# A change to a kernel

A Trainium2 kernel in Tile for eight cores. Each change is traced through the code before it is run; then its result is given, and at the end why.

## The reference

~~~python
import numpy as np
import jax
import jax.numpy as jnp
def _softmax(x, axis=-1):
    return jax.nn.softmax(x, axis=axis)
def _gelu(x):
    return jax.nn.gelu(x, approximate=True)
def _silu(x):
    return jax.nn.silu(x)
def _sigmoid(x):
    return jax.nn.sigmoid(x)
def _layernorm(x, axis=-1, eps=1e-05):
    m = jnp.mean(x, axis=axis, keepdims=True)
    v = jnp.var(x, axis=axis, keepdims=True)
    return (x - m) / jnp.sqrt(v + eps)
def _scatter_add(tgt, idx, src, axis=0):
    return tgt.at[idx].add(src)
def _segment_sum(src, seg, n):
    return jax.ops.segment_sum(src, seg, n)
kernel_name = 'mk_seq_preln_d1_jaxref_r8_7f64cf'
def setup_float32(seed: int=0):
    np.random.seed(seed)
    _w = jnp.asarray
    def _L0_attn_setup():
        import jax, jax.numpy as jnp
        import numpy as np
        B, S, D, H = (2, 256, 256, 16)
        HD = D // H
        def _alibi_slopes(num_heads):
            ratio = 2.0 ** (-8.0 / num_heads)
            return ratio ** jnp.arange(1, num_heads + 1, dtype=jnp.float32)
        key = jax.random.key(0)
        ks = jax.random.split(key, 9)
        sd = 1.0 / np.sqrt(D)
        inp = {'x': jax.random.normal(ks[0], (B, S, D), dtype=jnp.float32)}
        for i, name in enumerate(['Wq', 'Wk', 'Wv', 'Wo']):
            inp[name] = jax.random.normal(ks[1 + i], (D, D), dtype=jnp.float32) * sd
        for i, name in enumerate(['bq', 'bk', 'bv', 'bo']):
            inp[name] = jax.random.normal(ks[5 + i], (D,), dtype=jnp.float32) * 0.02
        return inp
    _L0_attn_in = _L0_attn_setup()
    def _L0_ffn_setup():
        import jax, jax.numpy as jnp
        import numpy as np
        EPS = 1e-08
        def _quantize(w):
            gamma = jnp.mean(jnp.abs(w))
            return jnp.clip(jnp.round(w / (gamma + EPS)), -1.0, 1.0)
        def _bitlinear(x, w):
            return jnp.matmul(x, _quantize(w).T)
        key = jax.random.key(0)
        k1, k2, k3, k4 = jax.random.split(key, 4)
        d, h = (256, 704)
        x = jax.random.normal(k1, (4, 256, d), dtype=jnp.float32)
        w1 = jax.random.normal(k2, (h, d), dtype=jnp.float32)
        w2 = jax.random.normal(k3, (h, d), dtype=jnp.float32)
        w3 = jax.random.normal(k4, (d, h), dtype=jnp.float32)
        return {'x': x, 'w1': w1, 'w2': w2, 'w3': w3}
    _L0_ffn_in = _L0_ffn_setup()
    _d = {'L0_attn_x': _L0_attn_in['x'], 'L0_attn_Wq': _L0_attn_in['Wq'], 'L0_attn_bq': _L0_attn_in['bq'], 'L0_attn_Wk': _L0_attn_in['Wk'], 'L0_attn_bk': _L0_attn_in['bk'], 'L0_attn_Wv': _L0_attn_in['Wv'], 'L0_attn_bv': _L0_attn_in['bv'], 'L0_attn_Wo': _L0_attn_in['Wo'], 'L0_attn_bo': _L0_attn_in['bo'], 'L0_ffn_w1': _L0_ffn_in['w1'], 'L0_ffn_w2': _L0_ffn_in['w2'], 'L0_ffn_w3': _L0_ffn_in['w3']}
    _x0 = _d['L0_attn_x']
    _d['L0_attn_x'] = jax.random.normal(jax.random.fold_in(jax.random.key(0), 1), (1, 2048, 256), dtype=_x0.dtype)
    del _x0
    return _d
def reference_float32(L0_attn_x, L0_attn_Wq, L0_attn_bq, L0_attn_Wk, L0_attn_bk, L0_attn_Wv, L0_attn_bv, L0_attn_Wo, L0_attn_bo, L0_ffn_w1, L0_ffn_w2, L0_ffn_w3):
    def _L0_attn_ref(x, Wq, bq, Wk, bk, Wv, bv, Wo, bo):
        import jax, jax.numpy as jnp
        import numpy as np
        B, S, D, H = (2, 256, 256, 16)
        HD = D // H
        def _alibi_slopes(num_heads):
            ratio = 2.0 ** (-8.0 / num_heads)
            return ratio ** jnp.arange(1, num_heads + 1, dtype=jnp.float32)
        b, s, d = x.shape
        def proj(W, bias):
            return (x @ W + bias).reshape(b, s, H, HD).transpose(0, 2, 1, 3)
        q, k, v = (proj(Wq, bq), proj(Wk, bk), proj(Wv, bv))
        scores = jnp.einsum('bhqd,bhkd->bhqk', q, k) / jnp.sqrt(jnp.float32(HD))
        distances = jnp.arange(1 - s, 1, dtype=jnp.float32)
        bias = _alibi_slopes(H)[None, :, None, None] * distances[None, None, None, :]
        scores = scores + bias
        causal = jnp.tril(jnp.ones((s, s), dtype=bool))[None, None]
        scores = jnp.where(causal, scores, jnp.finfo(scores.dtype).min)
        attn = jax.nn.softmax(scores, axis=-1)
        ctx = jnp.einsum('bhqk,bhkd->bhqd', attn, v)
        ctx = ctx.transpose(0, 2, 1, 3).reshape(b, s, d)
        return ctx @ Wo + bo
    def _L0_ffn_ref(x, w1, w2, w3):
        import jax, jax.numpy as jnp
        import numpy as np
        EPS = 1e-08
        def _quantize(w):
            gamma = jnp.mean(jnp.abs(w))
            return jnp.clip(jnp.round(w / (gamma + EPS)), -1.0, 1.0)
        def _bitlinear(x, w):
            return jnp.matmul(x, _quantize(w).T)
        x1 = _bitlinear(x, w1)
        x2 = _bitlinear(x, w2)
        hidden = jax.nn.sigmoid(x1) * x2
        return _bitlinear(hidden, w3)
    x = L0_attn_x
    x = x + _L0_attn_ref(_layernorm(x, axis=-1), L0_attn_Wq, L0_attn_bq, L0_attn_Wk, L0_attn_bk, L0_attn_Wv, L0_attn_bv, L0_attn_Wo, L0_attn_bo)
    x = x + _L0_ffn_ref(_layernorm(x, axis=-1), L0_ffn_w1, L0_ffn_w2, L0_ffn_w3)
    return x
_drawn_inputs = setup_float32
def setup_float32(seed=0):
    import zlib
    import numpy as np
    out = dict(_drawn_inputs(seed))
    spreads = {}
    factors = {'L0_attn_bq': 6.572, 'L0_attn_bk': 8.0}
    for name, (base, spread) in spreads.items():
        noise = np.random.default_rng([zlib.crc32(name.encode()), seed]).standard_normal(out[name].shape)
        drawn = base * np.exp(spread * noise) if base else spread * noise
        out[name] = jnp.asarray(drawn.astype(out[name].dtype))
    for name, factor in factors.items():
        out[name] = (out[name] * factor).astype(out[name].dtype)
    return out
def setup_inputs():
    return {k: jnp.asarray(v).astype(jnp.bfloat16) for k, v in setup_float32(0).items()}
def reference(**inputs):
    out = reference_float32(**{k: v.astype(jnp.float32) for k, v in inputs.items()})
    return jax.tree.map(lambda v: v.astype(jnp.bfloat16), out)
~~~

## The kernel

This version passes the check below. Parts that the changes do not touch are left out, as marked.

~~~python
import contextlib
import numpy as np
import ml_dtypes
import concourse.bass as bass
from concourse import mybir
BF = mybir.dt.bfloat16
F32 = mybir.dt.float32
I32 = mybir.dt.int32
ALU = mybir.AluOpType
ACTF = mybir.ActivationFunctionType
AX = mybir.AxisListType
S, D, H, HD = 2048, 256, 16, 16
NCH, CH = 4, 512
# ... lines 14 to 24 stand in the diff
GROUPS = [list(range(8))]
def input_shard_spec():
    return {}
def _split_bf16(v, n):
    out = []
    r = np.asarray(v, np.float64)
    for _ in range(n):
        a = r.astype(ml_dtypes.bfloat16)
        out.append(a)
        r = r - a.astype(np.float64)
    return out
def _tables():
    j = np.arange(S)
    aug = np.zeros((8, 2, 2, 32, S), ml_dtypes.bfloat16)
    for e in (16, 17):
        aug[:, 0, :, e] = 128 * (j // 128)
        aug[:, 0, :, e + 2] = j % 128
    aug[:, 0, :, 20:23] = 1.0
    for c in range(8):
        for h in range(2):
# ... lines 45 to 47 left out
            aug[c, 1, h, 16] = aug[c, 1, h, 18] = shi
            aug[c, 1, h, 17] = aug[c, 1, h, 19] = slo
            for k, part in enumerate(_split_bf16(-su * j - SHIFT, 3)):
                aug[c, 1, h, 20 + k] = part
    p = np.arange(128)
    tri = np.where(p[:, None] > p[None, :], -1e30, 0.0)
    return aug.reshape(8, 128, S), np.concatenate([np.eye(128), p[:, None] <= p[None, :], tri], 1).astype(ml_dtypes.bfloat16)
class _Task:
    __slots__ = ("eng", "dur", "deps", "fn", "prio", "alloc", "uses", "end", "idx")
class _Sched:
# ... lines 58 to 63 left out
    def add(self, eng, dur, fn, deps=(), prio=0.0, alloc=(), uses=()):
        t = _Task()
        t.eng, t.dur, t.fn, t.prio = eng, dur, fn, prio
        t.deps = [d if isinstance(d, tuple) else (d, None) for d in deps]
        t.alloc, t.uses, t.end, t.idx = list(alloc), [a[1] for a in alloc] + list(uses), None, len(self.tasks)
        for u in t.uses:
            self.users.setdefault(u, []).append(t)
        self.tasks.append(t)
        return t
# ... lines 73 to 94 left out
    def run(self):
        left = list(self.tasks)
        log = []
        while left:
# ... lines 99 to 104 left out
            eng = min(best, key=lambda k: min(e for e, _ in best[k]))
# ... lines 106 to 123 left out
def _layer_with_row_max(tc, ins, out, cst_d, srow_d):
# ... lines 125 to 127 left out
    with contextlib.ExitStack() as st:
        con = st.enter_context(tc.tile_pool(name="s_con", bufs=1))
        wk = st.enter_context(tc.tile_pool(name="s_wk", bufs=2))
        pbig = st.enter_context(tc.psum_pool(name="s_big", bufs=1))
        psm = st.enter_context(tc.psum_pool(name="s_sm", bufs=2))
        def ct(shape, dt, name):
            return con.tile(shape, dt, name=name)
# ... lines 135 to 137 left out
        ident, tri = cst[:, 0:128], cst[:, 128:256]
        ones = ct([128, 128], BF, "s_ones")
# ... lines 140 to 146 left out
        def layernorm(src, dst):
            stt = wk.tile([128, 6], F32, name="s_stt")
            mv = wk.tile([128, 2], F32, name="s_mv")
# ... lines 150 to 155 left out
        def transposed(src, dst):
            tp = psm.tile([128, 2, 128], BF, name="s_tp", tag="s")
# ... lines 158 to 166 left out
        with tc.For_i(0, H) as h:
# ... lines 168 to 195 left out
            for t in range(NT):
                n = 128 * (t + 1)
                sc = pbig.tile([128, S], F32, name="s_sc", tag="b")
# ... lines 199 to 207 left out
                pr = wk.tile([128, S], BF, name="s_pr")
                nc.scalar.activation(pr[:, 0:n], sc[:, 0:n], ACTF.Exp, bias=mx[:, 1:2])
                pT = wk.tile([128, S], BF, name="s_pT")
                for a in range(0, t + 1, 4):
                    m = min(4, t + 1 - a)
                    tp = psm.tile([128, 512], BF, name="s_tq", tag="s")
# ... lines 214 to 216 left out
                cx = psm.tile([128, 17], F32, name="s_cx", tag="s")
                for kb in range(t + 1):
                    nc.tensor.matmul(cx[:], lhsT=pT[:, 128 * kb:128 * kb + 128], rhs=v[:, kb], start=(kb == 0), stop=(kb == t))
                rz = wk.tile([128, 1], F32, name="s_rz")
                nc.vector.reciprocal(out=rz[:], in_=cx[:, 16:17])
                nc.vector.tensor_scalar(out=ctx[:, t, bass.ds(h * 16, 16)], in0=cx[:, 0:16], scalar1=rz[:], scalar2=None, op0=ALU.mult)
        wst = ct([128, 2, D], BF, "s_wo")
        nc.sync.dma_start(out=wst[:], in_=ins["L0_attn_Wo"].rearrange("(k p) d -> p k d", k=2))
        bo = ct([1, D], BF, "s_bo")
# ... lines 226 to 228 left out
        for i, n in enumerate(("w1", "w2", "w3")):
            P, A, B = (88, 8, D) if i < 2 else (128, 2, FF)
# ... lines 231 to 244 left out
            if i < 2:
                for a in range(8):
                    tp = psm.tile([128, 2, 88], BF, name="s_tw", tag="s")
# ... lines 248 to 250 left out
            else:
                for m in range(6):
                    pp = 128 if m < 5 else 64
                    tp = psm.tile([128, 2, 128], BF, name="s_t3", tag="s")
# ... lines 255 to 257 left out
        for t in range(NT):
# ... lines 259 to 262 left out
            po = psm.tile([128, D], F32, name="s_po", tag="s")
# ... lines 264 to 289 left out
def kernel(tc, ins, outs):
# ... lines 291 to 298 left out
    def own(ap):
        return ap[bass.ds(pid, 1)].squeeze(0)
# ... lines 301 to 303 left out
    with contextlib.ExitStack() as st:
        con = st.enter_context(tc.tile_pool(name="con", bufs=1))
        wk = st.enter_context(tc.tile_pool(name="wk", bufs=2))
        pP = st.enter_context(tc.tile_pool(name="pP", bufs=5))
        psc = st.enter_context(tc.psum_pool(name="psc", bufs=3))
        pctx = st.enter_context(tc.psum_pool(name="pctx", bufs=1))
        pm = st.enter_context(tc.psum_pool(name="pm", bufs=1))
        def ct(shape, dt, name):
            return con.tile(shape, dt, name=name)
        xg = [ct([128, 2, 512], BF, f"xg{c}") for c in range(2)]
        xg2 = ct([128, 2, 2, 512], BF, "xg2")
        gsum = ct([1, 8, 4], F32, "gsum")
        w12g = ct([128, 8, 2, 2, 88], BF, "w12g")
        w3g = ct([128, 8, 6, 32], BF, "w3g")
        gcnt = ct([1, 8, 4], F32, "gcnt")
        cA = ct([128, 2, 128], BF, "cA")
        cB = [ct([128, 2, 64], BF, f"cB{c}") for c in range(2)]
        oA = ct([128, 8, D], BF, "oA")
        oB = [ct([64, 8, D], BF, f"oB{c}") for c in range(2)]
        shared = [t[:] for t in [xg[1], xg2, gsum, w12g, w3g, gcnt, cA, oA] + cB + oB]
        st.enter_context(tc.manual_schedule())
        cc = st.enter_context(tc.collective(replica_groups=GROUPS, sems=12, shared_outs=shared))
        sem = dict(zip(("x1", "x2", "ws", "w", "c0", "c1", "c2", "c3", "oA", "oB0", "oB1", "g"), cc.sems))
# ... lines 327 to 381 stand in the diff
        ones = ct([128, 128], BF, "ones")
        nc.gpsimd.memset(ones[:], 1.0)
        onesf = ct([128, 128], F32, "onesf")
        nc.gpsimd.memset(onesf[:], 1.0)
        wab = ct([128, 4], F32, "wab")
        nc.gpsimd.memset(wab[:], 0.0)
        KQ = [ct([128, CH], BF, f"KQ{c}") for c in range(NCH)]
        KR = [ct([128, CH], BF, f"KR{c}") for c in range(NCH)]
        QR = [ct([128, CH], BF, f"QR{c}") for c in range(NCH)]
        bcol = ct([128, 1], F32, "bcol")
        xnTo = [ct([128, 2, 2, 64], BF, f"xnTo{a}") for a in range(2)]
        xnt = [ct([128, D], BF, f"xn{a}") for a in range(2)]
        stt = ct([128, 6, 6], F32, "stt")
        mv = ct([128, 6, 2], F32, "mv")
        rs = ct([128, 6, 2], F32, "rs")
        xnl = ct([128, 4, D], BF, "xnl")
        nmr = ct([128, 4], F32, "nmr")
        def stats(i, src):
            P = src.shape[0]
            nc.vector.bn_stats(out=stt[0:P, i], in_=src)
            nc.vector.bn_aggr(out=mv[0:P, i], in_=stt[0:P, i])
        def rstd(a, b):
            P = 64 if a == 4 else 128
            nc.vector.tensor_scalar(out=rs[0:P, a:b, 0], in0=mv[0:P, a:b, 1], scalar1=1e-5, scalar2=None, op0=ALU.add)
            nc.gpsimd.tensor_tensor(out=rs[0:P, a:b, 1], in0=rs[0:P, a:b, 0], in1=mhalf[0:P, 0:b - a], op=ALU.pow)
        def apply(eng, i, src, dst):
            P = dst.shape[0]
            eng.tensor_scalar(out=dst, in0=src, scalar1=mv[0:P, i, 0:1], scalar2=rs[0:P, i, 1:2], op0=ALU.subtract, op1=ALU.mult)
        def nm(a, b):
            nc.vector.scalar_tensor_tensor(out=nmr[:, a:b], in0=mv[:, a:b, 0], scalar=-1.0, in1=rs[:, a:b, 1], op0=ALU.mult, op1=ALU.mult)
        def act_apply(t):
            nc.scalar.activation(xnl[:, t], xl[:, t], ACTF.Identity, bias=nmr[:, t:t + 1], scale=rs[:, t, 1:2])
        pkA = psc.tile([128, CA], F32, name="pkA", tag="sc")
        pkB = pm.tile([128, CH - CA], F32, name="pkB", tag="m")
        def ln_first():
# ... lines 417 to 464 stand in the diff
        for i in range(NWARM):
            nc.tensor.matmul(warm[:], lhsT=zz[:, 0:128], rhs=zz[:], start=True, stop=True)
        ln_first()
        sch = _Sched(FREE0, {"sc": 3, "m": 1, "cx": 1, "pt": 6})
        pool_of = {"sc": (psc, "sc"), "m": (pm, "m"), "cx": (pctx, "cx")}
        add = sch.add
        V, T, A, PO, SP = nc.vector, nc.tensor, nc.scalar, nc.gpsimd, nc.sync
        tl = {}
        def ps(key, pool, shape, dt, name):
            p, tag = pool_of[pool]
            tl[key] = p.tile(shape, dt, name=name, tag=tag)
            return tl[key]
        def later(f, *a, **k):
            return lambda: f(*a, **k)
        def send(deps, prio, dst, src, name, inc, **pat):
            def fn():
                for d_, s_ in zip(dst, src):
                    cc.remote_dma_broadcast_einops(d_, s_, remote_sem=sem[name], **pat)
                cc.wait_inc(sem[name], inc, acquire=acq)
# ... lines 484 to 507 stand in the diff
            return wkq[:, k].rearrange("p a b c -> p (a b c)")
        def proj1(dep, prio):
            def aug0():
                a_ = ps("p1a", "sc", [128, CA], F32, "p1a")
                T.matmul(a_[:], lhsT=ident, rhs=aug[1][:, 0:CA], start=True, stop=False)
            def mk(k):
                if k == 0:
                    ps("p1b", "m", [128, CH - CA], F32, "p1b")
                T.matmul(tl["p1a"][:], lhsT=wk2(k), rhs=xnT(1, k)[:, 0:CA], start=False, stop=(k == 1))
                T.matmul(tl["p1b"][:], lhsT=wk2(k), rhs=xnT(1, k)[:, CA:CH], start=(k == 0), stop=(k == 1))
            t0 = add("PE", 0.15, aug0, [dep], prio, alloc=[("sc", "p1a")])
            t1 = add("PE", 0.43, later(mk, 0), [t0, dep], prio, alloc=[("m", "p1b")], uses=["p1a"])
            t2 = add("PE", 0.43, later(mk, 1), [t1], prio, uses=["p1a", "p1b"])
            r = []
            for dst, rr in ((KQ[1], slice(0, 64)), (QR[1], slice(64, 128))):
                r.append(add("ACT", 0.3, lambda dst=dst, rr=rr: A.activation(dst[0:64, 0:CA], tl["p1a"][rr], ACTF.Identity, bias=bcol[rr]), [t2], prio, uses=["p1a"]))
                r.append(add("DVE", 0.46, lambda dst=dst, rr=rr: V.scalar_tensor_tensor(out=dst[0:64, CA:CH], in0=tl["p1b"][rr], scalar=bcol[rr], in1=aug[1][rr, CA:CH], op0=ALU.add, op1=ALU.add), [t2], prio, uses=["p1b"]))
            QK[1] = r
            for dst, rr, q in ((QR[1], slice(64, 128), QR1), (KR[1], slice(0, 64), KR1)):
                q.append(add("ACT", 0.3, lambda dst=dst, rr=rr: A.activation(dst[64:128, 0:CA], tl["p1a"][rr], ACTF.Identity, bias=bcol[rr]), r, prio + 0.5, uses=["p1a"]))
                q.append(add("DVE", 0.46, lambda dst=dst, rr=rr: V.scalar_tensor_tensor(out=dst[64:128, CA:CH], in0=tl["p1b"][rr], scalar=bcol[rr], in1=aug[1][rr, CA:CH], op0=ALU.add, op1=ALU.add), r, prio + 0.5, uses=["p1b"]))
        def proj(c, dep, prio):
            key = f"kq{c}"
            def mk(k):
                if k == 0:
                    ps(key, "m", [128, 512], F32, "psm")
# ... lines 534 to 540 stand in the diff
            QK[c] = r
        def proj_v(c, deps, prio):
            key = f"v{c}"
            def mk():
                pv = ps(key, "m", [128, 4, 32], F32, "pv")
                for t in range(4):
                    for k in range(2):
                        T.matmul(pv[:, t], lhsT=xnT(c, k)[:, 128 * t:128 * t + 128], rhs=wst[:, 2, k], start=(k == 0), stop=(k == 1))
            t = add("PE", 0.25, mk, deps, prio, alloc=[("m", key)])
            VV[c] = add("DVE", 0.2, lambda: V.tensor_copy(out=vaug[c][:, :, :, 0:16], in_=tl[key][:].rearrange("p t (h e) -> p t h e", h=2)), [t], prio, uses=[key])
        glist = []
        for c in range(NCH):
            banks = [[(h, kb, 0)] for kb in range(4 * c) for h in range(2)]
# ... lines 554 to 557 left out
            for i, g in enumerate(gs):
                glist.append((c, g, i == 0, i == len(gs) - 1))
# ... lines 560 to 563 left out
        E_, AV_, M_, CTX, LASTS = {}, {}, {}, {}, []
        def scores(gis):
            for gi in gis:
                c, g, _, _ = glist[gi]
                ps(("s", gi), "sc", [128, 2, 512], F32, "sc")
            for gi in gis:
                c, g, _, _ = glist[gi]
                sc = tl["s", gi]
                for b, pieces in enumerate(g):
                    off = 0
                    for (h, kb, q0) in pieces:
# ... lines 575 to 578 left out
                        pr = slice(32 * rg, 32 * rg + 32)
# ... lines 580 to 590 left out
        def av(gi):
            c, g, first, last = glist[gi]
            if first:
                ps(("cx", c), "cx", [128, 4, 2, 32], F32, "cx")
            cx = tl["cx", c]
# ... lines 596 to 602 left out
        def attention(c):
# ... lines 604 to 610 left out
            for gp in gps:
# ... lines 612 to 617 left out
                pr = gp[0] - 2.0
# ... lines 619 to 633 left out
        def normalise(c, dep, gi):
            pr = PRN[c]
            rz = rzall[:, c]
# ... lines 637 to 639 left out
            if cs is not None:
                dep = add("DVE", 0.21, lambda: V.tensor_copy(out=cs[:], in_=tl["cx", c][:, :, :, 0:17]), [dep], gi - 3.0, uses=[("cx", c)])
            else:
                u = [("cx", c)]
            def src():
                return cs if cs is not None else tl["cx", c]
            t1 = add("DVE", 0.12, lambda: V.reciprocal(out=rz, in_=src()[:, :, :, 16:17]), [dep], pr, uses=u)
            t2 = add("DVE", 0.2, lambda: V.tensor_tensor(out=cn[:], in0=src()[:, :, :, 0:16], in1=rz.broadcast_to([128, 4, 2, 16]), op=ALU.mult), [t1], pr, uses=u)
            key = f"ct{c}"
            pool = "m" if c < NCH - 1 else "sc"
            def tr():
                tp = ps(key, pool, [32, 512], BF, "tpc")
                for t in range(4):
                    T.transpose(tp[:, t * 128:(t + 1) * 128], cn[:, t].rearrange("p h e -> p (h e)"), ident)
            t3 = add("PE", 0.4, tr, [t2], pr, alloc=[(pool, key)])
            t4 = add("DVE", 0.33, lambda: V.tensor_copy(out=cT[c][:], in_=tl[key][:]), [t3], pr, uses=[key])
            dst = cA[:, :, 64 * (1 - c):64 * (2 - c)] if c < 2 else cB[c - 2][:]
            def fn():
                for h in range(2):
                    cc.remote_dma_broadcast_einops(dst[:, h], cT[c][16 * h:16 * h + 16], remote_sem=sem[f"c{c}"], rearrange="R p (S f) -> S (R p) f")
                cc.wait_inc(sem[f"c{c}"], 32, acquire=[dst])
# ... lines 661 to 677 left out
        def ffn_weights():
            sums = []
            for d_, s_, du in ((wa12[:], w12s[0:88].rearrange("p i d -> p (i d)"), 0.2), (wa3[:], w3s[:], 0.25)):
                sums.append(add("DVE", du, later(V.tensor_scalar, out=d_.bitcast(I16), in0=s_.bitcast(I16), scalar1=0x7FFF, scalar2=None, op0=ALU.bitwise_and), [TF], 2.0))
# ... lines 682 to 690 left out
            t = add("DVE", 0.07, lambda: V.tensor_copy(out=wab[:, 0:3], in_=tl["pa"][:, 0:3]), [t], 3.5, uses=["pa"])
            t = add("PE", 0.1, lambda: T.matmul(ps("p1", "m", [1, 4], F32, "ps1")[:], lhsT=onesf[:, 0:1], rhs=wab[:], start=True, stop=True), [t], 5.0, alloc=[("m", "p1")])
            ws = ct([1, 4], F32, "ws")
            t = add("DVE", 0.07, lambda: V.tensor_copy(out=ws[:], in_=tl["p1"][:]), [t], 5.0, uses=["p1"])
            t = send([t], 5.0, [gsum[:]], [ws[:]], "ws", 16, repeat="R p f -> S p R f")
            t = add("DVE", 0.1, lambda: V.tensor_reduce(out=gsr[:], in_=gsum[:].rearrange("p r f -> p f r"), axis=AX.X, op=ALU.add), [(t, W)], 8.0)
            t = add("PE", 0.1, lambda: T.matmul(ps("p2", "m", [128, 4], F32, "ps2")[:], lhsT=onesf[0:1, :], rhs=gsr[:], start=True, stop=True), [t], 8.0, alloc=[("m", "p2")])
            t = add("DVE", 0.07, lambda: V.tensor_scalar(out=wth[:, 0:3], in0=tl["p2"][:, 0:3], scalar1=1.0 / (FF * D), scalar2=1e-8, op0=ALU.mult, op1=ALU.add), [t], 8.0, uses=["p2"])
            t0 = add("DVE", 0.07, lambda: V.tensor_scalar(out=wth[:, 3:6], in0=wth[:, 0:3], scalar1=-0.5, scalar2=None, op0=ALU.mult), [t], 8.0)
            t = add("DVE", 0.07, lambda: V.tensor_scalar(out=wth[:, 0:3], in0=wth[:, 0:3], scalar1=0.5, scalar2=None, op0=ALU.mult), [t0], 8.0)
            q = []
            for i, s_, t_, d_, P, da, db in ((2, w3s[:], tmp3[:], w3r[:], 32, 0.31, 0.86), (0, w12s[0:88, 0], tmp[:, 0], w12q[:, 0], 88, 0.2, 0.4), (1, w12s[0:88, 1], tmp[:, 1], w12q[:, 1], 88, 0.2, 0.4)):
                u = add("DVE", da, later(V.tensor_scalar, out=t_, in0=s_, scalar1=wth[0:P, 3 + i:4 + i], scalar2=None, op0=ALU.is_lt), [t], 9.0)
                q.append(add("DVE", db, later(V.scalar_tensor_tensor, out=d_, in0=s_, scalar=wth[0:P, i:i + 1], in1=t_, op0=ALU.is_gt, op1=ALU.subtract), [u], 9.0))
            pm_ = []
            for a, b, m in ((0, 80, 5), (80, 88, 1)):
                dv = w3q[:, 8 * a:8 * b].rearrange("p (m r e) -> p r m e", m=m, r=8)
                pm_.append(add("POOL", 0.7 if m == 5 else 0.13, later(PO.tensor_copy, out=dv, in_=w3r[:].rearrange("p (r h) -> p r h", r=8)[:, :, a:b].rearrange("p r (m e) -> p r m e", m=m)), [q[0]], 9.0))
            def tr():
                tp = ps("tpw", "m", [128, 2, 2, 88], BF, "tpw")
                for k in range(2):
                    for i in range(2):
                        T.transpose(tp[:, k, i], w12q[:, i, k * 128:(k + 1) * 128], ident[0:88, 0:88])
            t = add("PE", 0.3, tr, q[1:], 11.0, alloc=[("m", "tpw")])
            o1 = add("DVE", 0.25, lambda: V.tensor_copy(out=w12o[:], in_=tl["tpw"][:]), [t], 11.0, uses=["tpw"])
            def tr3():
                tp = ps("tpv", "m", [128, 6, 32], BF, "tpv")
                for m in range(6):
                    n = 16 if m < 5 else 8
                    T.transpose(tp[0:8 * n, m], w3q[:, 128 * m:128 * m + 8 * n], ident[0:32, 0:32])
# ... lines 721 to 723 left out
            t = add("PE", 0.25, tr3, pm_, 12.0, alloc=[("m", "tpv")])
            o2 = add("DVE", 0.25, ev3, [t], 12.0, uses=["tpv"])
            def snd():
                cc.remote_dma_broadcast_einops(w12g[:].rearrange("p s k i h -> p s (k i h)"), w12o[:].rearrange("p k i h -> p (k i h)"), remote_sem=sem["w"], repeat="R p f -> S p R f")
                cc.remote_dma_broadcast_einops(w3g[:].rearrange("p s m d -> p s (m d)"), w3o[:].rearrange("p m d -> p (m d)"), remote_sem=sem["w"], repeat="R p f -> S p R f")
                cc.wait_inc(sem["w"], 32, acquire=[w12g[:], w3g[:]])
            t = add("POOL", 0.6, snd, [o1, o2], 12.0)
            loc = []
            for i in range(2):
                for k in range(2):
                    loc.append(add("POOL", 0.76, later(PO.tensor_copy, out=w12T[:, k, i, 0:640].rearrange("p (m r e) -> p r m e", m=5, r=8), in_=w12g[:, :, k, i, 0:80].rearrange("p r (m e) -> p r m e", m=5)), [(t, W + 0.5)], 17.0))
                    loc.append(add("POOL", 0.1, later(PO.tensor_copy, out=w12T[:, k, i, 640:704].rearrange("p (r e) -> p r e", r=8), in_=w12g[:, :, k, i, 80:88]), [(t, W + 0.5)], 17.0))
            WG["T"], WG["g"] = loc, (t, W + 0.5)
        xbA = ct([128, D], F32, "xbA")
# ... lines 738 to 755 stand in the diff
            y = ct([P, D], F32, "y" + nm)
            stt = ct([P, 6], F32, "st" + nm)
            mv = ct([P, 2], F32, "mv" + nm)
            sm = ct([P, 2], F32, "sm" + nm)
            xn2 = ct([P, D], BF, "xn2" + nm)
            x2T = ct([128, 2, P], BF, "x2T" + nm)
            th = ct([128, 6, P], F32, "th" + nm)
            hd = ct([128, 6, P], BF, "hd" + nm)
            ob = ct([P, D], BF, "ob" + nm)
            pr = iter(prs)
            p = next(pr)
            def k(x):
                return x + nm
            def wo_(h):
                if h == 0:
                    ps(k("po"), pl[0], [P, D], F32, "po")
                T.matmul(tl[k("po")][:], lhsT=cl[:, h], rhs=wo[:, h], start=(h == 0), stop=(h == 1))
            if not tail:
                t = add("PE", 0.22, later(wo_, 0), ctx + XB, p, alloc=[(pl[0], k("po"))])
                t = add("PE", 0.22, later(wo_, 1), [t], p, uses=[k("po")])
                ty = add("DVE", 0.34, lambda: V.tensor_tensor(out=y[:], in0=tl[k("po")][:], in1=xb, op=ALU.add), [t], p, uses=[k("po")])
                y_ = lambda: y[:]
                yu = []
# ... lines 779 to 791 stand in the diff
                yu = [k("po")]
            t = add("DVE", 0.34, lambda: V.bn_stats(out=stt[:], in_=y_()), [ty], p, uses=yu)
            t = add("DVE", 0.07, later(V.bn_aggr, out=mv[:], in_=stt[:]), [t], p)
            t = add("DVE", 0.07, later(V.tensor_scalar, out=sm[:, 0:1], in0=mv[:, 1:2], scalar1=1e-5, scalar2=None, op0=ALU.add), [t], p)
            t = add("POOL", 0.45, later(PO.tensor_tensor, out=sm[:, 1:2], in0=sm[:, 0:1], in1=mhalf[0:P, 0:1], op=ALU.pow), [t], p - 20)
            t = add("DVE", 0.32, lambda: V.tensor_scalar(out=xn2[:], in0=y_(), scalar1=mv[:, 0:1], scalar2=sm[:, 1:2], op0=ALU.subtract, op1=ALU.mult), [t], p, uses=yu)
            ycp = [add("ACT", 0.45, lambda: A.activation(y[:], tl[k("po")][:], ACTF.Identity), [t], p, uses=yu)] if tail else []
            p = next(pr)
            def tr():
                tp = ps(k("t2"), pl[1], [128, 2, P], BF, "tp2")
                for kk in range(2):
                    T.transpose(tp[:, kk], xn2[:, kk * 128:(kk + 1) * 128], ident[0:P, 0:P])
            t = add("PE", 0.22 * f32, tr, [t], p, alloc=[(pl[1], k("t2"))])
            tx = add("DVE", 0.2, lambda: V.tensor_copy(out=x2T[:], in_=tl[k("t2")][:]), [t], p, uses=[k("t2")])
            def parts(ms):
                full = [m for m in ms if m < 5]
                r = [(128, slice(full[0], full[-1] + 1), slice(0, len(full)))]
                if 5 in ms:
                    r.append((64, slice(5, 6), slice(len(full), len(full) + 1)))
                return r
            hds = []
            for ms in (((0, 1, 2), (3, 4, 5)) if P == 128 else (tuple(range(6)),)):
                for i in range(2):
                    p = next(pr)
                    key = k(f"f{i}{ms[0]}")
                    pool = pl[2 + i]
                    def mm(j, i=i, ms=ms, key=key, pool=pool):
# ... lines 819 to 831 left out
                    else:
                        def gate(ms=ms, key=key):
                            for (pp, a, b) in parts(ms):
                                V.scalar_tensor_tensor(out=hd[0:pp, a], in0=th[0:pp, a], scalar=1.0, in1=tl[key][0:pp, b], op0=ALU.add, op1=ALU.mult)
                        hds.append(add("DVE", 0.5, gate, [t, tt], p, uses=[key]))
            p = next(pr)
            def o_(m):
                if m == 0:
                    ps(k("p2"), pl[4], [P, D], F32, "p2")
                pp = 128 if m < 5 else 64
                T.matmul(tl[k("p2")][:], lhsT=hd[0:pp, m], rhs=w3g[0:pp, :, m], start=(m == 0), stop=(m == 5))
            for m in range(6):
                t = add("PE", 0.22, later(o_, m), hds + [WG["g"]] if m == 0 else [t], p, alloc=[(pl[4], k("p2"))] if m == 0 else (), uses=[] if m == 0 else [k("p2")])
            t = add("DVE", 0.34, lambda: V.scalar_tensor_tensor(out=ob[:], in0=tl[k("p2")][:], scalar=0.5, in1=y[:], op0=ALU.mult, op1=ALU.add), [t] + ycp, p, uses=[k("p2")])
            t = send([t], p, [oall[:]], [ob[:]], osem, 16, repeat="R p f -> S p R f")
            for c, a in stores:
                add("SP", 0.4, later(SP.dma_start, out=out[c * CH:(c + 1) * CH, :].rearrange("(r p) d -> p r d", r=8), in_=oall[a:a + 64]), [(t, W)], 100.0)
        gok = ct([128, 2, 8 * NCH], F32, "gok")
        gsm = ct([128, 4], F32, "gsm")
        gout = ct([1, 4], F32, "gout")
        gt = ct([1, 1], F32, "gt")
        nc.gpsimd.memset(gsm[:], 0.0)
        def guard(pr):
            rzf = rzall[:].rearrange("p c t h o -> p (c t h o)")
            t = add("DVE", 0.08, later(V.tensor_scalar, out=gok[:, 0], in0=rzf, scalar1=1e-30, scalar2=None, op0=ALU.is_ge), [CTX[c, "rz"] for c in range(NCH)], pr)
            t = add("DVE", 0.08, later(V.scalar_tensor_tensor, out=gok[:, 1], in0=rzf, scalar=1e30, in1=gok[:, 0], op0=ALU.is_le, op1=ALU.mult), [t], pr)
            t = add("DVE", 0.08, later(V.tensor_reduce, out=gsm[:, 0:1], in_=gok[:, 1], axis=AX.X, op=ALU.add), [t], pr)
            t = add("PE", 0.1, lambda: T.matmul(ps("psg", "sc", [1, 4], F32, "psg")[:], lhsT=onesf[:, 0:1], rhs=gsm[:], start=True, stop=True), [t], pr, alloc=[("sc", "psg")])
            t = add("DVE", 0.08, lambda: V.tensor_copy(out=gout[:], in_=tl["psg"][:]), [t], pr, uses=["psg"])
# ... lines 861 to 887 stand in the diff
    with tc.If(bad == 1):
        _layer_with_row_max(tc, ins, out, cst_d, srow_d)
    keep.close()
~~~

## The check

Each version is built for the chip and then run in the instruction-level simulator with its race detector on. The run must end, and the outputs must be finite and agree with the reference within bounds. A version can fail by a data race, a semaphore race, a deadlock, NaN or inf, wrong values, a read of memory that it has not written, or a refusal by the build. The simulator fills memory that was never written with NaN and refuses most reads of bytes that still belong to an earlier tile. Tile gives a tile its slot at its first write; tiles of one tag take their slots in the order in which the code first writes them, while other ready work may be reordered; a deadlock over slots is found when the kernel is built. The race detector takes semaphore waits and drains, with what follows from them, as order. Queue order serves between TensorE's matmuls and transposes, except in the row-tile case below; on another engine it does not order a compute instruction's write after an earlier compute instruction's read, whatever the distance. It also counts as data races, when nothing orders them, two engines on one PSUM bank and 32-partition quadrant, reads included; two matmuls from different row tiles of one tiling mode into one bank and quadrant; and two Pool instructions in which different Q7 cores both read or both write the same 16 partitions, the cores being counted from each operand's start partition. A wait on an engine's compute instruction covers its earlier compute instructions. Most reads of SBUF or PSUM bytes last written under another tensor's name are refused, padding included.

## Change 1, to the kernel above

~~~diff
--- before.py
+++ after.py
@@ -14,11 +14,10 @@
 FF = 704
 CA = 192
 NWARM = 14
-FREE0 = {"PE": 16.9, "ACT": 17.6, "DVE": 18.0, "POOL": 17.0, "SP": 17.0}
-TQ0 = 18.0
-TW = 19.0
-TX = 18.4
-TF = 18.0
+FREE0 = {"PE": 17.0, "ACT": 17.3, "DVE": 18.0, "POOL": 18.2, "SP": 17.0}
+TQ0 = 17.6
+TX, TX2 = 17.0, 20.4
+TF = 19.0
 SD, TD, AD = 0.54, 0.11, 0.31
 PRN = (5.0, 11.0, 22.0, -50.0)
 SHIFT = 40.0
@@ -327,55 +326,46 @@
         xo = [ct([128, D], BF, f"xo{a}") for a in range(2)]
         xown = own(x.rearrange("(c s p) d -> s c p d", s=8, p=64))
         xl = ct([128, 4, D], BF, "xl")
-        for t, eng in ((0, nc.sync), (2, nc.scalar)):
-            eng.dma_start(out=xl[:, t:t + 2], in_=x[128 * t:128 * t + 256].rearrange("(t p) d -> p t d", p=128))
-        nc.scalar.preload_act_table_set("exp_and_others")
         wst = ct([128, 3, 2, 32], BF, "wst")
         wsrc = [own(ins[n].rearrange("(k p) (s e) -> s p k e", p=128, s=8)) for n in ("L0_attn_Wq", "L0_attn_Wk", "L0_attn_Wv")]
         cst = ct([128, 256], BF, "cst")
         ident = cst[:, 0:128]
         keep01 = cst[:, 128:256]
-        bst = ct([1, 2, 32], BF, "bst")
+        bcb = ct([128, 1], BF, "bcb")
+        nc.gpsimd.memset(bcb[:], 0.0)
         aug = [ct([128, CH], BF, f"aug{c}") for c in range(NCH)]
         asrc = own(aug_d)
+        w12s = ct([128, 2, D], BF, "w12s")
+        w3s = ct([32, FF], BF, "w3s")
+        wo = ct([128, 2, D], BF, "wo")
+        bvt = ct([128, 2], BF, "bvt")
+        bo = ct([1, D], BF, "bo")
+        xB = ct([64, 2, D], BF, "xB")
         def load_aug(c):
             nc.sync.dma_start(out=aug[c][:], in_=asrc[:, c * CH:(c + 1) * CH])
-        w12s = ct([128, 2, D], BF, "w12s")
-        w3s = ct([32, FF], BF, "w3s")
-        nc.scalar.dma_start(out=xo[0][0:64], in_=xown[1])
+        for t, eng in ((0, nc.sync), (2, nc.scalar)):
+            eng.dma_start(out=xl[:, t:t + 2], in_=x[128 * t:128 * t + 256].rearrange("(t p) d -> p t d", p=128))
+        nc.sync.dma_start(out=xo[0][0:64], in_=xown[1])
+        nc.scalar.preload_act_table_set("exp_and_others")
         nc.scalar.dma_start(out=cst[:], in_=cst_d[:, 0:256])
         nc.sync.dma_start(out=wst[:, 1], in_=wsrc[1])
         nc.sync.dma_start(out=wst[:, 0], in_=wsrc[0])
-        for q, n in enumerate(("L0_attn_bq", "L0_attn_bk")):
-            nc.sync.dma_start(out=bst[:, q], in_=own(ins[n].rearrange("(s o e) -> s o e", s=8, o=1)))
         load_aug(0)
+        for q, n in enumerate(("L0_attn_bk", "L0_attn_bq")):
+            src = own(ins[n].rearrange("(s h e o) -> s h e o", s=8, h=2, o=1))
+            for h in range(2):
+                (nc.sync if q else nc.scalar).dma_start(out=bcb[64 * q + 32 * h:64 * q + 32 * h + 16], in_=src[h])
         for c2 in range(2):
             nc.sync.dma_start(out=xo[1][64 * c2:64 * c2 + 64], in_=xown[2 + c2])
         nc.sync.dma_start(out=wst[:, 2], in_=wsrc[2])
         load_aug(1)
-        wo = ct([128, 2, D], BF, "wo")
-        for h in range(2):
-            nc.sync.dma_start(out=wo[:, h], in_=ins["L0_attn_Wo"].rearrange("(r h e) d -> h r e d", r=8, h=2)[h])
-        bvt = ct([128, 2], BF, "bvt")
-        for h in range(2):
-            nc.sync.dma_start(out=bvt[:, h:h + 1], in_=ins["L0_attn_bv"].rearrange("(r h e o) -> h r e o", r=8, h=2, o=1)[h])
-        bo = ct([1, D], BF, "bo")
-        nc.sync.dma_start(out=bo[:], in_=ins["L0_attn_bo"].rearrange("(o d) -> o d", o=1))
-        load_aug(2)
-        nc.sync.dma_start(out=xo[0][64:128], in_=xown[0])
-        load_aug(3)
-        xB = ct([64, 2, D], BF, "xB")
-        for c2 in range(2):
-            nc.sync.dma_start(out=xB[:, c2], in_=xown[2 + c2])
-        for i, n in enumerate(("L0_ffn_w1", "L0_ffn_w2")):
-            nc.gpsimd.dma_start(out=w12s[0:88, i], in_=own(ins[n].rearrange("(s p) d -> s p d", s=8)))
-        nc.gpsimd.dma_start(out=w3s[:], in_=own(ins["L0_ffn_w3"].rearrange("(s p) f -> s p f", s=8)))
         mhalf = ct([128, 2], F32, "mhalf")
         nc.gpsimd.memset(mhalf[:], -0.5)
         wkq = ct([128, 2, 2, 2, 32], BF, "wkq")
         nc.gpsimd.memset(wkq[:], 0.0)
-        brow = ct([1, 2, 2, 32], BF, "brow")
-        nc.gpsimd.memset(brow[:], 0.0)
+        bscl = ct([128, 1], F32, "bscl")
+        nc.gpsimd.memset(bscl[0:64], 1.0)
+        nc.gpsimd.memset(bscl[64:128], 0.25)
         vaug = [ct([128, 4, 2, 17], BF, f"vaug{c}") for c in range(NCH)]
         for c in range(NCH):
             nc.gpsimd.memset(vaug[c][:], 1.0)
@@ -417,48 +407,53 @@
             stats(0, xl[:, 0])
             stats(1, xl[:, 1])
             rstd(0, 2)
+            stats(4, xo[0][0:64])
+            rstd(4, 5)
             stats(2, xl[:, 2])
-            stats(3, xl[:, 3])
             nm(0, 2)
-            rstd(2, 4)
             act_apply(0)
             act_apply(1)
-            stats(4, xo[0][0:64])
-            rstd(4, 5)
+            stats(3, xl[:, 3])
+            rstd(2, 4)
+            apply(nc.vector, 4, xo[0][0:64], xnt[0][0:64])
+            tp = pctx.tile([128, 2, 192], BF, name="tp", tag="cx")
+            for k in range(2):
+                nc.tensor.transpose(tp[:, k, 0:64], xnt[0][0:64, k * 128:(k + 1) * 128], ident[0:64, 0:64])
             for i, q, f in ((0, 1, 1.0), (1, 0, 0.25)):
-                nc.gpsimd.tensor_scalar(out=wkq[:, :, i, :, 0:16], in0=wst[:, q].rearrange("p k (h e) -> p k h e", h=2), scalar1=f, scalar2=None, op0=ALU.mult)
+                nc.vector.tensor_scalar(out=wkq[:, :, i, :, 0:16], in0=wst[:, q].rearrange("p k (h e) -> p k h e", h=2), scalar1=f, scalar2=None, op0=ALU.mult)
+            nc.vector.tensor_copy(out=xnTo[0][:, 1], in_=tp[:, :, 0:64])
+            cc.remote_dma_broadcast_einops(xg[1][:], xnTo[0][:, 1], remote_sem=sem["x1"], repeat="R p k f -> S p k (R f)")
+            cc.wait_inc(sem["x1"], 16, acquire=[xg[1][:]])
+            for i, n in enumerate(("L0_ffn_w1", "L0_ffn_w2")):
+                nc.gpsimd.dma_start(out=w12s[0:88, i], in_=own(ins[n].rearrange("(s p) d -> s p d", s=8)))
+            nc.gpsimd.dma_start(out=w3s[:], in_=own(ins["L0_ffn_w3"].rearrange("(s p) f -> s p f", s=8)))
             apply(nc.vector, 2, xl[:, 2], xnl[:, 2])
             apply(nc.vector, 3, xl[:, 3], xnl[:, 3])
-            for i, q, f in ((0, 1, 1.0), (1, 0, 0.25)):
-                nc.gpsimd.tensor_scalar(out=brow[:, i, :, 0:16], in0=bst[:, q].rearrange("p (h e) -> p h e", h=2), scalar1=f, scalar2=None, op0=ALU.mult)
-            apply(nc.vector, 4, xo[0][0:64], xnt[0][0:64])
             tps = [psc.tile([128, 512], BF, name=f"tpx{k}", tag="sc") for k in range(2)]
             for k in range(2):
                 for t in range(4):
                     nc.tensor.transpose(tps[k][:, t * 128:(t + 1) * 128], xnl[:, t, k * 128:(k + 1) * 128], ident)
-            tp = pctx.tile([128, 2, 64], BF, name="tp", tag="cx")
-            for k in range(2):
-                nc.tensor.transpose(tp[:, k], xnt[0][0:64, k * 128:(k + 1) * 128], ident[0:64, 0:64])
-            for k in range(2):
-                nc.vector.tensor_copy(out=xg[0][:, k], in_=tps[k][:])
-            nc.vector.tensor_copy(out=xnTo[0][:, 1], in_=tp[:])
-            cc.remote_dma_broadcast_einops(xg[1][:], xnTo[0][:, 1], remote_sem=sem["x1"], repeat="R p k f -> S p k (R f)")
-            cc.wait_inc(sem["x1"], 16, acquire=[xg[1][:]])
+            nc.vector.tensor_copy(out=xg[0][:, 0], in_=tps[0][:])
+            nc.scalar.copy(out=xg[0][:, 1], in_=tps[1][:])
             for pk, a, b in ((pkA, 0, CA), (pkB, CA, CH)):
                 nc.tensor.matmul(pk[:], lhsT=ident, rhs=aug[0][:, a:b], start=True, stop=False)
-            bias_cols()
+            nc.vector.tensor_tensor(out=bcol[:], in0=bcb[:], in1=bscl[:], op=ALU.mult)
             for k in range(2):
                 for pk, a, b in ((pkA, 0, CA), (pkB, CA, CH)):
                     nc.tensor.matmul(pk[:], lhsT=wkq[:, k].rearrange("p a b c -> p (a b c)"), rhs=xnT(0, k)[:, a:b], start=False, stop=(k == 1))
+            stats(5, xo[1][:])
+            rstd(5, 6)
             for dst, r in ((KQ[0], slice(0, 64)), (QR[0], slice(64, 128))):
                 nc.scalar.activation(dst[0:64, 0:CA], pkA[r], ACTF.Identity, bias=bcol[r])
                 nc.vector.tensor_scalar(out=dst[0:64, CA:CH], in0=pkB[r], scalar1=bcol[r], scalar2=None, op0=ALU.add)
+            apply(nc.vector, 5, xo[1][:], xnt[1][:])
+            for k in range(2):
+                nc.tensor.transpose(tp[:, k, 64:192], xnt[1][:, k * 128:(k + 1) * 128], ident)
+            nc.vector.tensor_copy(out=xnTo[1][:].rearrange("p c k r -> p k c r"), in_=tp[:, :, 64:192].rearrange("p k (c r) -> p k c r", c=2))
+            cc.remote_dma_broadcast_einops(xg2[:].rearrange("p c k r -> p (c k) r"), xnTo[1][:].rearrange("p c k r -> p (c k) r"), remote_sem=sem["x2"], repeat="R p k f -> S p k (R f)")
+            cc.wait_inc(sem["x2"], 16, acquire=[xg2[:]])
         def xnT(c, k):
             return xg[c][:, k] if c < 2 else xg2[:, c - 2, k]
-        def bias_cols():
-            pb = pctx.tile([128, 1], F32, name="pb", tag="cx")
-            nc.tensor.matmul(pb[:], lhsT=brow[:].rearrange("p a b c -> p (a b c)"), rhs=ones[0:1, 0:1], start=True, stop=True)
-            nc.vector.tensor_copy(out=bcol[:], in_=pb[:])
         zz = ct([128, 512], BF, "zz")
         nc.vector.memset(zz[:], 0.0)
         warm = pctx.tile([128, 512], F32, name="warm", tag="cx")
@@ -484,24 +479,6 @@
             acq = [d_ for d_ in dst]
             return add("POOL", 0.3 * len(dst), fn, deps, prio)
         W = 2.1
-        def ln_send(a, dep, prio):
-            P = (64, 128)[a]
-            key = f"xs{a}"
-            def tr():
-                tp = ps(key, "m", [128, 2, P], BF, "tp")
-                for k in range(2):
-                    T.transpose(tp[:, k], xnt[a][0:P, k * 128:(k + 1) * 128], ident[0:P, 0:P])
-            def ev():
-                tp = tl[key]
-                if a == 0:
-                    V.tensor_copy(out=xnTo[0][:, 1], in_=tp[:])
-                else:
-                    V.tensor_copy(out=xnTo[1][:].rearrange("p c k r -> p k c r"), in_=tp[:].rearrange("p k (c r) -> p k c r", c=2))
-            t = add("PE", 0.2, tr, [dep], prio, alloc=[("m", key)])
-            e = add("DVE", 0.2, ev, [t], prio, uses=[key])
-            if a == 0:
-                return send([e], prio, [xg[1][:]], [xnTo[0][:, 1]], "x1", 16, repeat="R p k f -> S p k (R f)")
-            return send([e], prio, [xg2[:].rearrange("p c k r -> p (c k) r")], [xnTo[1][:].rearrange("p c k r -> p (c k) r")], "x2", 16, repeat="R p k f -> S p k (R f)")
         QK, VV, KRT, QR1, KR1 = {}, {}, [], [], []
         QK[0] = [TQ0]
         def wk2(k):
@@ -534,7 +511,7 @@
                 T.matmul(tl[key][:], lhsT=wk2(k), rhs=xnT(c, k), start=(k == 0), stop=(k == 1))
             t1 = add("PE", 0.43, later(mk, 0), [dep], prio, alloc=[("m", key)])
             t2 = add("PE", 0.43, later(mk, 1), [t1], prio, uses=[key])
-            e = add("DVE", 0.66, lambda: V.scalar_tensor_tensor(out=KQ[c][:], in0=tl[key][:], scalar=bcol[:], in1=aug[c][:], op0=ALU.add, op1=ALU.add), [t2], prio, uses=[key])
+            e = add("DVE", 0.66, lambda: V.scalar_tensor_tensor(out=KQ[c][:], in0=tl[key][:], scalar=bcol[:], in1=aug[c][:], op0=ALU.add, op1=ALU.add), [t2, LD[f"aug{c}"]], prio, uses=[key])
             r = []
             for dst, src in ((QR[c][0:64], KQ[c][64:128]), (QR[c][64:128], KQ[c][64:128]), (KR[c][64:128], KQ[c][0:64])):
                 r.append((add("SP", 0.55, later(SP.dma_start, out=dst, in_=src), [e], prio), 1.9))
@@ -738,18 +715,23 @@
         xbB = ct([64, 2, D], F32, "xbB")
         XB, BVB = [], []
         bvb = ct([128, 2, 128], BF, "bvb")
+        xhl = ct([128, D], BF, "xhl")
+        ii = ct([128, 64], BF, "ii")
         def resid(pr):
-            b = [add("DVE", 0.16, later(V.tensor_scalar, out=bvb[:, h], in0=ones[:], scalar1=bvt[:, h:h + 1], scalar2=None, op0=ALU.mult), [TW], pr) for h in range(2)]
-            BVB.extend(b)
+            b = [add("DVE", 0.16, later(V.tensor_scalar, out=bvb[:, h], in0=ones[:], scalar1=bvt[:, h:h + 1], scalar2=None, op0=ALU.mult), [LD[f"bv{h}"]], pr) for h in range(2)]
             def mk(h):
                 if h == 0:
                     ps("pbb", "m", [128, D], F32, "pbb")
                 T.matmul(tl["pbb"][:], lhsT=(bvb[:, 0], bvb[:, 1], ones[0:1, :])[h], rhs=(wo[:, 0], wo[:, 1], bo[:])[h], start=(h == 0), stop=(h == 2))
             for h in range(3):
-                t = add("PE", 0.22, later(mk, h), b if h == 0 else [t], pr, alloc=[("m", "pbb")] if h == 0 else (), uses=["pbb"])
-            XB.append(add("DVE", 0.34, lambda: V.tensor_tensor(out=xbA[:], in0=xo[0][:], in1=tl["pbb"][:], op=ALU.add), [t], pr, uses=["pbb"]))
-            for c in range(1):
-                XB.append(add("DVE", 0.34, lambda c=c: V.tensor_tensor(out=xbB[:, c], in0=xB[:, c], in1=tl["pbb"][0:64], op=ALU.add), [t], pr, uses=["pbb"]))
+                t = add("PE", 0.22, later(mk, h), b + [LD["wo0"], LD["wo1"], LD["bo"]] if h == 0 else [t], pr, alloc=[("m", "pbb")] if h == 0 else (), uses=["pbb"])
+            XB.append(add("DVE", 0.34, lambda: V.tensor_tensor(out=xbA[:], in0=xo[0][:], in1=tl["pbb"][:], op=ALU.add), [t, LD["xo"]], pr, uses=["pbb"]))
+            for c in range(2):
+                XB.append(add("DVE", 0.34, lambda c=c: V.tensor_tensor(out=xbB[:, c], in0=xB[:, c], in1=tl["pbb"][0:64], op=ALU.add), [t, LD[f"xB{c}"]], pr, uses=["pbb"]))
+            h1 = add("DVE", 0.2, later(V.tensor_copy, out=xhl[0:64], in_=xbB[:, 1]), XB[-1:], pr + 5)
+            BVB.append(add("DVE", 0.34, later(V.tensor_tensor, out=xhl[64:128], in0=xbB[:, 1], in1=xhl[0:64], op=ALU.subtract), [h1], pr + 5))
+            BVB.append(add("DVE", 0.08, later(V.tensor_copy, out=ii[0:64], in_=ident[0:64, 0:64]), [0.0], pr + 5))
+            BVB.append(add("DVE", 0.08, later(V.tensor_copy, out=ii[64:128], in_=ident[64:128, 64:128]), [0.0], pr + 5))
         def ffn(P, cl, ctx, xb, oall, osem, stores, prs, pl, tail=False):
             nm = osem
             f32 = P / 128
@@ -779,13 +761,10 @@
             else:
                 def pre():
                     po = ps(k("po"), pl[0], [P, D], F32, "po")
-                    T.matmul(po[:], lhsT=ident[0:P, 0:P], rhs=xb, start=True, stop=False)
-                    for h in range(2):
-                        T.matmul(po[:], lhsT=bvb[:, h, 0:P], rhs=wo[:, h], start=False, stop=False)
-                    T.matmul(po[:], lhsT=ones[0:1, 0:P], rhs=bo[:], start=False, stop=False)
+                    T.matmul(po[:], lhsT=ii[:], rhs=xhl[:], start=True, stop=False)
                 def wot(h):
                     T.matmul(tl[k("po")][:], lhsT=cl[:, h], rhs=wo[:, h], start=False, stop=(h == 1))
-                t = add("PE", 0.6, pre, BVB + [CTX[3, "rz"]], p + 10, alloc=[(pl[0], k("po"))])
+                t = add("PE", 0.22, pre, BVB + [CTX[3, "rz"]], p + 10, alloc=[(pl[0], k("po"))])
                 for h in range(2):
                     ty = t = add("PE", 0.15, later(wot, h), [t] + ctx, p, uses=[k("po")])
                 y_ = lambda: tl[k("po")][:]
@@ -861,27 +840,31 @@
             t = send([t], pr, [gcnt[:]], [gout[:]], "g", 16, repeat="R p f -> S p R f")
             t = add("DVE", 0.08, lambda: V.tensor_reduce(out=gt[:], in_=gcnt[:, :, 0], axis=AX.X, op=ALU.add), [(t, W)], pr)
             add("DVE", 0.08, later(V.tensor_scalar, out=flag[:], in0=gt[:], scalar1=float(8 * 128 * 8 * NCH), scalar2=None, op0=ALU.is_lt), [t], pr)
+        wosrc = ins["L0_attn_Wo"].rearrange("(r h e) d -> h r e d", r=8, h=2)
+        bvsrc = ins["L0_attn_bv"].rearrange("(r h e o) -> h r e o", r=8, h=2, o=1)
         proj_v(0, [TQ0], 0.5)
         proj1(TX, -1.5)
-        d5 = [add("DVE", 0.34, later(V.bn_stats, out=stt[:, 5], in_=xo[1][:]), [0.0], -1.2)]
-        d5.append(add("DVE", 0.07, later(V.bn_aggr, out=mv[:, 5], in_=stt[:, 5]), d5[-1:], -1.2))
-        d5.append(add("DVE", 0.07, later(V.tensor_scalar, out=rs[:, 5, 0:1], in0=mv[:, 5, 1:2], scalar1=1e-5, scalar2=None, op0=ALU.add), d5[-1:], -1.2))
-        d5.append(add("POOL", 0.45, later(PO.tensor_tensor, out=rs[:, 5, 1:2], in0=rs[:, 5, 0:1], in1=mhalf[:, 0:1], op=ALU.pow), d5[-1:], -1.2))
-        d5.append(add("DVE", 0.27, later(apply, V, 5, xo[1][:], xnt[1][:]), d5[-1:], 0.0))
-        x2 = ln_send(1, d5[-1], -1.0)
+        LD = {}
+        for key, fn in (("wo0", later(SP.dma_start, out=wo[:, 0], in_=wosrc[0])), ("wo1", later(SP.dma_start, out=wo[:, 1], in_=wosrc[1])),
+                        ("bv0", later(SP.dma_start, out=bvt[:, 0:1], in_=bvsrc[0])), ("bv1", later(SP.dma_start, out=bvt[:, 1:2], in_=bvsrc[1])),
+                        ("bo", later(SP.dma_start, out=bo[:], in_=ins["L0_attn_bo"].rearrange("(o d) -> o d", o=1))),
+                        ("aug2", later(load_aug, 2)), ("aug3", later(load_aug, 3)),
+                        ("xo", later(SP.dma_start, out=xo[0][64:128], in_=xown[0])),
+                        ("xB0", later(SP.dma_start, out=xB[:, 0], in_=xown[2])), ("xB1", later(SP.dma_start, out=xB[:, 1], in_=xown[3]))):
+            LD[key] = (add("SP", 0.55, fn, [0.0], 1.0 + 0.01 * len(LD)), 2.0)
         ffn_weights()
         proj_v(1, [TX], 4.0)
-        proj(2, (x2, W), 2.0)
-        proj_v(2, [(x2, W)], 9.5)
+        proj(2, TX2, 2.0)
+        proj_v(2, [TX2], 9.5)
         resid(1.0)
-        proj(3, (x2, W), 7.0)
-        proj_v(3, [(x2, W)], 17.0)
+        proj(3, TX2, 7.0)
+        proj_v(3, [TX2], 17.0)
         KRT.append((add("SP", 0.55, later(SP.dma_start, out=KR[0][64:128], in_=KQ[0][0:64]), list(QK[0]), 0.0), 1.9))
         for c in range(NCH):
             attention(c)
         ffn(128, cA, [CTX[0], CTX[1]], xbA[:], oA, "oA", ((1, 0), (0, 64)), (16.0, 18.0, 20.0, 21.0, 22.0, 23.0, 25.0), ("m", "m", "m", "m", "m"))
-        ffn(64, cB[0], [CTX[2]], xbB[:, 0], oB[0], "oB0", ((2, 0),), (26.0, 28.0, 30.0, 32.0, 34.0), ("m", "m", "m", "m", "m"))
-        ffn(64, cB[1], [CTX[3]], xB[:, 1], oB[1], "oB1", ((3, 0),), (-50.0,) * 5, ("cx", "sc", "sc", "sc", "sc"), True)
+        ffn(64, cB[0], [CTX[2]], xbB[:, 0], oB[0], "oB0", ((2, 0),), (24.0, 26.0, 34.0, 34.0, 34.0), ("m", "m", "m", "m", "m"))
+        ffn(64, cB[1], [CTX[3]], None, oB[1], "oB1", ((3, 0),), (-50.0,) * 5, ("cx", "sc", "sc", "sc", "sc"), True)
         guard(-10.0)
         sch.run()
     bad = nc.values_load(flag[:], min_val=0, max_val=1)
~~~

### Trace

1. The hunks in order:
   - Constants: FREE0 and TQ0 are retimed, TW is dropped, TX2 is new, TF moves.
   - Loads: bst and brow give way to bcb [128,1] BF and bscl [128,1] F32. The loads of wo, bvt, bo, aug2, aug3, xo[0][64:128] and xB leave the prologue. The w12s and w3s loads move.
   - ln_first: the order changes. tp becomes [128,2,192] under tag cx. wkq scaling goes to DVE, one xg[0] evacuation goes to ACT, and the x2 send moves in. pb is gone.
   - ln_send is deleted. proj waits for LD.
   - resid: both xbB columns are computed, with xhl and ii new.
   - ffn tail: one matmul replaces four.
   - End: LD tasks are added, d5 and x2 removed, and some priorities change.

2. Does bcol still hold the right values? wkq is viewed as p (a b c), so its columns are 64*i + 32*h + e. The loop `((0, 1, 1.0), (1, 0, 0.25))` puts K at i=0 with factor 1 and Q at i=1 with factor 0.25. The new loop over `("L0_attn_bk", "L0_attn_bq")` writes `bcb[64 * q + 32 * h:64 * q + 32 * h + 16]`:
   - q=0, h=0: rows 0:16 from bk.
   - q=0, h=1: rows 32:48 from bk.
   - q=1, h=1: rows 96:112 from bq.

   bscl is 1.0 on rows 0:64 and 0.25 on 64:128. Rows 16:32 and the like keep the 0.0 of the memset. The value matches; 0.25 is exact.

3. Are the bcb writes ordered and legal? The Pool memset covers all 128 rows and comes first in code. The four DMAs from SP and ACT write disjoint partitions, so only memset to DMA and DMA to the DVE multiply need waits, and those are tracked tile accesses. The source `src[h]` is [16,1], equal to the destination. The two bscl memsets touch disjoint partitions, so between these two no two Q7 cores write the same 16. In the multiply both SBUF inputs start at partition 0, which avoids the two-quadrant hang that the Trainium skill describes for VectorE.

4. Can the cx slot jam? pctx has bufs=1. First writes in code order are warm, tp, then `("cx", 0)`. warm is last written before `ln_first()` runs. tp is written twice: columns 0:64, then 64:192 after the chunk-0 projections, and last read by the copy to xnTo[1]. The scheduled tasks follow all of that in code. Nothing that tp's second half needs comes from a cx tile: xnt[1] comes from xo[1], mv and rs. No cycle appears. Removing pb removes one tenant.

5. Is there a bank conflict on tp? 2*192*2 = 768 bytes, one bank. DVE reads `tp[:, :, 0:64]` while PE could start the 64:192 transposes. The columns are disjoint but the bank is common, and the Trainium skill's PSUM page says such a pair collides whatever the columns. Tile orders two engines on one bank within a tensor, so the transposes wait for the copy. The K=64 and K=128 transposes both start at row 0. Each transposed run has even length on a 4-byte start (64*2 and 384 bytes), so elements land in place.

6. Is every column read from tp written? k=0 and 1 get 0:64 from xnt[0][0:64], and 64:192 from xnt[1] with 128 rows. The reads cover exactly these. The rearrange `(c r)` with c=2 gives r=64, as xnTo[1] has.

7. Are statistics available before use? rstd(4,5) uses P=64; mv rows 0:64 of slot 4 are written by stats(4). rstd(5,6) takes P=128 and mhalf[:,0:1]. apply on slots 2 and 3 follows stats(2), stats(3), rstd(2,4). nm(0,2) covers the only two act_apply calls. Closed.

8. PSUM tag sc has three slots: tps[0], tps[1], pkA in first-write order. tps[1] is now read by ACT and tps[0] by DVE; they are different tiles, hence different banks. The ACT copy from PSUM to bf16 SBUF is legal. pkB alone holds tag m until its DVE readers finish, before any scheduled m tile.

9. Do the moved sends deadlock? x1's inputs are xo[0], statistics and ident, all local. x2's are local as well: xo[1], xnt[1]. If `wait_inc` held Pool, x1 would be awaited before rstd(5,6); every core still sends x1 without needing any peer's data, so arrivals come and x2 follows.

10. LD tasks: is each load emitted before its reader? `LD` is filled before proj(2), resid and proj(3) run. Readers name their task:
    - aug2 and aug3 in proj's DVE task.
    - bv0 and bv1 in bvb.
    - wo0, wo1 and bo at the first pbb matmul; the later ones chain.
    - xo for xbA; xB0 and xB1 for xbB.

    wo is also read by ffn, whose first block depends on XB, and whose tail depends on BVB, which depends on XB[-1:]. xo[0][0:64] has its own earlier load. proj1 uses aug[1], loaded in the prologue.

11. Could pbb block slot m? It needs SP loads, with deps [0.0], and `bvb`, which DVE computes from bvt and ones, and no PSUM. Its users end at the three XB adds. h1 and BVB read only SBUF. No dependence returns to m.

12. Does the tail add the same residual? Before: x + bv·Wo + bo by four matmuls. Now xbB[:,1] = xB[:,1] + pbb[0:64], where pbb rows are all that bias. xhl[0:64] is bf16(xbB) and xhl[64:128] is the remainder, in0 and in1 both at partition 0, output at 64. ii stacks two 64x64 identities: `ident[64:128, 64:128]` is identity. So ii.T @ xhl is hi + lo, error near 2^-17. K=128, M=64, N=256 fits `po` [64,256]. `start=True` is there once, and wot ends with stop at h=1. xb=None is unused in the printed tail lines.

13. wkq on DVE: the Pool memset comes first, then DVE writes 0:16 of each 32, and PE reads later. w12s and w3s loads sit on Pool before ffn_weights reads rows 0:88. SBUF growth is under 1 KiB. Whether left-out lines still name TW is not visible.

14. Weighing. No fault stands. The riskiest new access is the late PE write into tp beside the DVE read in one bank, closed by Tile's same-bank ordering. Next is the hi/lo residual, closed by BVB's chain to XB. The forecast is a pass, the remaining doubt lying in unseen lines.

Verdict before the run: it passes the check (chance of passing: 79 in 100).

### Result

The version passed the check.

## Why change 1 passed

A near version gave wrong values:

~~~text
AssertionError: relative error 5.813591e-02 > 2e-2
assert 0.05813591262154118 < 0.02
~~~

From that version to this one:

~~~diff
--- before.py
+++ after.py
@@ -333,4 +333,5 @@
         keep01 = cst[:, 128:256]
         bcb = ct([128, 1], BF, "bcb")
+        nc.gpsimd.memset(bcb[:], 0.0)
         aug = [ct([128, CH], BF, f"aug{c}") for c in range(NCH)]
         asrc = own(aug_d)
@@ -366,5 +367,4 @@
         nc.gpsimd.memset(bscl[0:64], 1.0)
         nc.gpsimd.memset(bscl[64:128], 0.25)
-        nc.gpsimd.memset(bcb[:], 0.0)
         vaug = [ct([128, 4, 2, 17], BF, f"vaug{c}") for c in range(NCH)]
         for c in range(NCH):
~~~

The place where the change could most easily have broken is the bias column. The four bias DMAs fill only rows 0:16, 32:48, 64:80 and 96:112 of bcb, so the zeros elsewhere must come from `nc.gpsimd.memset(bcb[:], 0.0)`, which covers all 128 rows. Tile keeps overlapping writes in code order, so whichever stands later wins.

In this version the memset stands directly under the bcb tile, before the loop whose DMAs write `bcb[64 * q + 32 * h:64 * q + 32 * h + 16]`. The DMAs overwrite the zeros, and `in0=bcb[:], in1=bscl[:]` yields the real biases.

The near version differs only in the memset's position: it followed the bscl memsets, hence the DMAs. It waited for them properly, then erased them. No race or NaN arises; bcol is zero, K and Q lose bk and bq, and the run reports `relative error 5.813591e-02 > 2e-2`. The setup scales these biases by 6.572 and 8.0, which likely makes the loss visible. The deciding rule, code order between tracked writes, follows from the code and this run.

The other risk, PE writing tp columns 64:192 beside DVE's read of 0:64, is closed by Tile's same-bank ordering.

On a chip. No chip run of this version is shown, and a pass in the simulator leaves that open.

The trace in hindsight. The forecast was right. Step 3 decided it: "The Pool memset covers all 128 rows and comes first in code", which is the very line the near version moved. Step 2 added that the unfilled rows keep the memset's zero. Step 14 nevertheless ranked the tp bank as riskiest and did not name the memset order. Step 13's "SBUF growth is under 1 KiB" holds: per partition the new xhl takes 512 bytes, ii 128, bscl 4 and bcb 2, while the removal of bst (128) and brow (256) gives back 384, a net of 262 before padding. The pass settles step 13's doubt about left-out lines naming TW. Step 9's condition on `wait_inc` does not arise: by default it executes nothing and holds no engine, and this core's later accesses to the buffers in `acquire=` wait for the count.

To carry over. When a full-tile memset and partial loads write the same tile, check that the memset precedes the loads in the code; Tile orders the writes as written, so a later memset silently erases the data.
